# A change to a kernel

A Trainium2 kernel in raw Bass. Each change is traced through the code before it is run; then its result is given, and at the end why.

## The inputs

The reference program's inputs, by name, type and shape:

~~~text
x: float32 [100000, 32]
src: int32 [25000]
dst: int32 [25000]
edge_attr_10: float32 [25000, 10]
edge_attr_3: float32 [25000, 3]
edge_weight: float32 [25000]
L0_gnn_W1: float32 [10, 16]
L0_gnn_W2: float32 [16, 896]
L1_gnn_Wq: float32 [4, 32, 32]
L1_gnn_Wk: float32 [4, 32, 32]
L1_gnn_Wv: float32 [4, 32, 32]
L1_gnn_Wout: float32 [32, 32]
~~~

## The kernel

This version passes the check below. Parts that the changes do not touch are left out, as marked.

~~~python
import numpy as np
import concourse.bass as bass
from concourse import mybir
from contextlib import ExitStack
F32 = mybir.dt.float32
I32 = mybir.dt.int32
BF16 = mybir.dt.bfloat16
F16 = mybir.dt.float16
ALU = mybir.AluOpType
ACT = mybir.ActivationFunctionType
AX = mybir.AxisListType.X
P = 128
FEAT = 32
EMB = 10
HID = 16
MOUT = 8
# ... lines 17 to 22 stand in the diff
FAR = 1.0e30
STEP_FAR = 200.0
def build_gnn(nc, x, src, dst, attr10, attr3, weight, W1, W2, Wq, Wk, Wv, Wout, out):
    N = x.shape[0]
    E = src.shape[0]
    GA = 7
# ... lines 29 to 32 left out
    SC = 4 * MOUT
    VU = 2 * MOUT
    OG = 3 * MOUT
# ... lines 36 to 48 stand in the diff
    ND = NG
# ... lines 50 to 56 stand in the diff
    PAIRS = CT // 2
    assert NCHUNK * CT == T and CT % 2 == 0 and HALF <= P and 2 * T <= 512
# ... lines 59 to 62 left out
    SLICE1 = {g: d for d, g in enumerate(g for g in range(-1, NG) if g not in (2, 5, 8, 11, 14, 16, 17, 20, 22, 24, 25, 27))}
# ... lines 64 to 75 left out
    assert all(m in SLICE1 for m in MARKS[1:-1])
# ... lines 77 to 79 left out
    F1 = FEAT + 1
    ctx = ExitStack()
    with ctx:
        def sb(name, shape, dt=F32):
            return ctx.enter_context(nc.sbuf_tensor(name, shape, dt))
        def pb(name, cols=512):
            return ctx.enter_context(nc.psum_tensor(name, [P, cols], F32))
        def sem(name):
            return ctx.enter_context(nc.semaphore(name))
        def part(area, at, *dims, parts=P):
            n = int(np.prod(dims))
            v = area[0:parts, at:at + n]
            names = "abcd"[:len(dims)]
            return v.rearrange(f"p ({' '.join(names)}) -> p {' '.join(names)}", **dict(zip(names, dims))) \
                if len(dims) > 1 else v
# ... lines 95 to 117 left out
        agg = sb("agg_or_stacks", [P, T * FEAT])
        h1d_area = sb("h1d_or_products", [P, T * FEAT])
# ... lines 120 to 139 stand in the diff
        assert at <= T * FEAT
        hflat = hrow.rearrange("p t u c -> p (t u) c")
        assert ROW * 2 == UNITS * VU
        prod = part(h1d_area, 0, 2 * GA, HID, OG)
        at = 2 * GA * HID * OG
        msgT = part(h1d_area, at, FEAT, GA + 1)
# ... lines 146 to 154 left out
        hid = sb("hid", [P, 2, GA, HID])
# ... lines 156 to 159 left out
        at = 0
# ... lines 161 to 169 left out
        at = 0
# ... lines 171 to 198 left out
        whole_far = part(run_flat, at, 1)
        at += 1
# ... lines 201 to 209 stand in the diff
        dhi = sb("dst_steps_high", [P, T], F16)
        dlo = sb("dst_steps_low", [P, T], F16)
        one_col = sb("one_column", [P, 1], F16)
# ... lines 213 to 219 left out
        dsqr = sb("dsqr", [P, DR, FEAT])
        dstat = sb("dstat", [P, 4, DR])
# ... lines 222 to 233 stand in the diff
        stat_d = part(late, CT * P // 2, 4, T)
        fixrow = sb("fixrow", [P, FEAT])
# ... lines 236 to 244 left out
        at = 0
# ... lines 246 to 276 left out
        at = 0
        w2s = part(h1d_area, at, HID, OG, parts=SC)
        at += HID * OG
        w2d = part(h1d_area, at, HID, MOUT, parts=VU)
        at += HID * MOUT
        w2e = part(h1d_area, at, HID, MOUT, parts=VU)
# ... lines 283 to 298 stand in the diff
        small = pb("small")
        turn = [pb("turnA"), pb("turnB")]
        tens = [pb("tens0", 1024), pb("tens1", 1024)]
        sums = pb("sums")
        outs = sums[:, 0:GA * OUTS].rearrange("p (t o) -> p t o", o=OUTS)
        found_in = [sums, turn[1]]
# ... lines 305 to 307 left out
        at = 2 * T
# ... lines 309 to 326 left out
        s_prev = sem("dst_before_loaded")
        s_borders = sem("borders_loaded")
# ... lines 329 to 334 stand in the diff
        s_wTs = sem("turned_weights_on_sbuf")
# ... lines 336 to 340 left out
        s_id = sem("identity_ready")
# ... lines 342 to 358 left out
        s_var = sem("variance_summed")
# ... lines 360 to 367 stand in the diff
        s_tens = sem("tensor_product_ready")
        s_tfree = sem("tensor_product_read_by_vector")
        s_tact = sem("tensor_product_read_by_scalar")
        s_half = sem("first_tiles_halved")
        s_sumA = sem("first_tiles_summed")
        s_sumB = sem("outputs_summed")
# ... lines 374 to 383 left out
        s_hid = sem("hidden_ready")
# ... lines 385 to 443 left out
        def past(g, n):
            return g > n
        def fits(g):
            return g < NG
        def spread(ap, axis, dims):
            full = [slice(None)] * (len(ap.shape) + 1)
# ... lines 450 to 460 stand in the diff
            sp.wait_ge(s_pad, 1)
            edge_loads(sp, dst_i, dst, s_dst)
            edge_loads(sp, idx_s, src, s_src)
            sp.wait_ge(s_padf, 1)
            edge_loads(sp, unit.rearrange("p t c -> p (t c)"), attr3, s_feat)
            edge_loads(sp, wn, weight, s_feat)
            edge_loads(sp, emb.rearrange("p t c -> p (t c)"), attr10, s_feat)
            border = dst[0:(P - 1) * T].rearrange("(p n) -> p n", n=T)[:, T - 1:T]
            sp.dma_start(edge_i[1:P, 0:1], border, allow_slow_non_contiguous=True).then_inc(s_borders, 16)
            border = dst[T:(P - 1) * T].rearrange("(p n) -> p n", n=T)[:, 0:1]
            sp.dma_start(edge_i[0:P - 2, 1:2], border, allow_slow_non_contiguous=True).then_inc(s_borders, 16)
# ... lines 472 to 482 left out
            def load(d):
                n = rows_of(d)
                if d > 1:
                    sp.wait_ge(s_dout[d % 2], d // 2 * 16)
                sp.dma_start(xin[0:DP, d % 2, 0:n, :].rearrange("p r f -> p (r f)"), slice_of(xrows, d, n)
                             ).then_inc(s_xl[d % 2], 16)
                if n == DLAST:
                    sp.dma_start(xin[0:DREM, d % 2, DLAST, :], x[DP * RPP:N, :]).then_inc(s_xl[d % 2], 16)
            def store(d):
                n = rows_of(d)
                sp.wait_ge(s_ddone, d + 1)
                sp.dma_start(slice_of(orows, d, n), xin[0:DP, d % 2, 0:n, :].rearrange("p r f -> p (r f)")
                             ).then_inc(s_dout[d % 2], 16)
                if n == DLAST:
                    sp.dma_start(out[DP * RPP:N, :], xin[0:DREM, d % 2, DLAST, :]).then_inc(s_dout[d % 2], 16)
            def store_runs(i):
                a, b = MARKS[i] * GA, MARKS[i + 1] * GA
                sp.wait_ge(s_runc, MARKS[i + 1])
                sp.dma_start(rs_rows[:, a:b], run[:, a:b]).then_inc(s_rs, 16)
            load(0)
            load(1)
            sp.wait_ge(s_zero, 1)
            sp.dma_start(rs[NONE_ROW:NONE_ROW + P, :], zero_row).then_inc(s_zeroD, 16)
            sp.wait_ge(s_srcS, 1)
            for a in range(2):
                sp.dma_start(src_cols[a * HALF:(a + 1) * HALF, :], src_turned[:, a, :]).then_inc(s_srcD, 16)
            sp.wait_ge(s_srcD, 32)
            src_flat = src_cols.rearrange("(o t) e -> o (t e)", o=1)
            def spread_src(c):
                rows = src_flat[:, c * (CT * P):(c + 1) * (CT * P)]
# ... lines 513 to 523 stand in the diff
                if g in MARKS[1:]:
                    store_runs(MARKS.index(g) - 1)
            store_runs(len(MARKS) - 2)
            for c in range(1, C1 + 1):
                sp.wait_ge(s_S, c)
                spread_src(c)
                if c == 1:
                    sp.wait_ge(s_fixd, 16)
                    sp.dma_start(run[:, :, :], rs_rows).then_inc(s_back, 16)
# ... lines 533 to 538 left out
            for j in range(STEPS):
                if C1 + j + 1 < NCHUNK:
                    sp.wait_ge(s_S, C1 + j + 1)
# ... lines 542 to 546 left out
            sp.wait_ge(s_dout[0], 16 * (ND // 2))
            sp.wait_ge(s_dout[1], 16 * (ND // 2 + 1))
        @block.gpsimd
        def _(pool):
            nc.gpsimd.memset(ident[:], 0.0).then_inc(s_id0, 1)
            nc.gpsimd.iota(row_base[:], [[0, 1]], base=0, channel_multiplier=T).then_inc(s_base, 1)
            nc.gpsimd.iota(no_row_i[:], [[0, 1]], base=NONE_ROW, channel_multiplier=1).then_inc(s_base, 1)
            pool.wait_ge(s_id0, 1)
# ... lines 555 to 561 stand in the diff
                elif t == 11:
                    pool.wait_ge(s_w2p, 1)
                elif t == 12:
                    pool.wait_ge(s_cen, 1)
                elif t == 13:
                    pool.wait_ge(s_h, 1)
                elif t == 14:
# ... lines 569 to 576 stand in the diff
            pool.wait_ge(s_idx, 1)
# ... lines 578 to 621 left out
        def _(act):
# ... lines 623 to 641 left out
            nc.scalar.activation(length, length2, ACT.Sqrt).then_inc(s_vstd, 1)
            act.wait_ge(s_srcT, 1)
            nc.scalar.copy(src_turned, turn[1][0:HALF, 0:2 * P].rearrange("p (a e) -> p a e", a=2)).then_inc(s_srcS, 1)
            act.wait_ge(s_wT, 1)
            nc.scalar.copy(wqkvT, turn[0][0:FEAT, 0:3 * P].rearrange("p (a e) -> p a e", a=3)).then_inc(s_wTs, 1)
            act.wait_ge(s_gps, 1)
            nc.scalar.activation(gu[:, 0, :], sums[0:FEAT, 0:P], ACT.Copy, scale=float(FEAT) ** -0.5)
            nc.scalar.activation(gu[:, 1, :], sums[0:FEAT, P:2 * P], ACT.Copy,
                                 scale=1.0 / HEADS).then_inc(s_gsb, 1)
            act.wait_ge(s_gsb, 1)
            for t in range(4):
                rows = slice(t * FEAT, (t + 1) * FEAT)
                act.dma_start(gbd[rows, t, :], gu[:, 0, :]).then_inc(s_gbd, 16)
                act.dma_start(ubd[rows, t, :], gu[:, 1, :]).then_inc(s_gbd, 16)
            def square(n):
                act.wait_ge(s_cen, n + 1)
                nc.scalar.activation(sqr, cen, ACT.Square).then_inc(s_sq, 1)
# ... lines 659 to 666 stand in the diff
            def dense_deviation(d):
                act.wait_ge(s_dvar, d + 1)
                nc.scalar.activation(dstat[0:DP, 2, :], dstat[0:DP, 1, :], ACT.Sqrt, bias=eps[0:DP, 0:1],
                                     scale=1.0 / FEAT).then_inc(s_dstd, 1)
            def stage_emb(n):
                nc.scalar.copy(embB[:], cols(emb, n)).then_inc(s_embB, 1)
            def take_emb(n):
                act.wait_ge(s_embT, n + 1)
                nc.scalar.copy(embT[:], small[0:GA * EMB, 0:P]).then_inc(s_embS, 1)
            def hidden(n, b):
                act.wait_ge(s_hps, n + 1)
# ... lines 678 to 703 stand in the diff
                    act.wait_ge(s_run, g - 1)
                nc.scalar.copy(sameT[:, b, :, 1:], cols(same, g)[:, None, :].to_broadcast([P, FEAT, GA])
                               ).then_inc(s_same, 1)
            def gates(g):
                act.wait_ge(s_vmix, g + 1)
                nc.scalar.activation(gate[:, 0], outs[:, :, 0:VU], ACT.Tanh).then_inc(s_tanh, 1)
            def keep_run(g, b):
                act.wait_ge(s_run, g + 1)
                nc.scalar.copy(cols(run, g), runT[:, b, :, 1:].rearrange("p f t -> p t f")).then_inc(s_runc, 1)
            act.wait_ge(s_flags, 1)
            stage_emb(0)
# ... lines 715 to 723 stand in the diff
            square(1)
            turned(0, 0, range(2, NCH))
            deviation(1)
            dense_deviation(0)
            def group(k, b):
# ... lines 729 to 762 stand in the diff
            act.wait_ge(s_gbd, 16 * 8)
# ... lines 764 to 771 left out
            def compare(c, pairs):
                of = cols(bias_q, c, CT)
                to = cols(greater, c, CT)
                for i in pairs:
                    act.wait_ge(s_diff, c * PAIRS + (i + 1))
                    bank = found_in[i % 2]
                    for j in range(2):
                        t = 2 * i + j
                        last = nc.scalar.activation(below[:, t % 4], bank[:, j * T:(j + 1) * T], ACT.Sigmoid,
                                                    bias=of[:, t:t + 1], scale=256.0, accum_out=to[:, t:t + 1])
                    last.then_inc(s_cnt, 1)
# ... lines 783 to 791 left out
            def dst_deviation(j):
                act.wait_ge(s_dv, j + 1)
                nc.scalar.activation(cols(stat_d[:, 2, :], j, BW), cols(stat_d[:, 2, :], j, BW), ACT.Sqrt,
                                     bias=eps[:, 0:1], scale=1.0 / FEAT).then_inc(s_dd, 1)
# ... lines 796 to 810 left out
            def src_deviation(g):
                act.wait_ge(s_bv, g + 1)
                nc.scalar.activation(cols(stat_d[:, 3, :], g), cols(stat_d[:, 3, :], g), ACT.Sqrt, bias=eps[:, 0:1],
                                     scale=1.0 / FEAT).then_inc(s_bd, 1)
            def take_turned(g, b):
# ... lines 816 to 819 left out
                nc.scalar.copy(rowsT[0:3 * FEAT, b, 1, :], turn[0][0:3 * FEAT, 2 * P:4 * P]).then_inc(s_hdS, 1)
# ... lines 821 to 831 left out
            def first_segments(g, b):
                act.wait_ge(s_num, g + 1)
                for t in range(GA):
                    last = nc.scalar.activation(
                        head_rows[:, t, :], numer[:, b, :, 1 + t], ACT.Copy,
                        scale=last_of_first[:, g * GA + t:g * GA + t + 1])
                last.then_inc(s_hb, 1)
            def take_out(g):
                act.wait_ge(s_osum, g + 1)
                nc.scalar.copy(cols(aggr, g).rearrange("p t f -> p (t f)"), out_rows).then_inc(s_orow, 1)
                if fits(g + 1):
                    nc.scalar.copy(head_rows[:, GA, :], head_sum).then_inc(s_hkeep, 1)
# ... lines 844 to 870 left out
        def _(pe):
            pe.wait_ge(s_id, 2)
            pe.wait_ge(s_srcf, 1)
            for a in range(2):
                mm = nc.tensor.transpose(turn[1][0:HALF, a * P:(a + 1) * P], srcf[:, a * HALF:(a + 1) * HALF], ident[:])
            mm.then_inc(s_srcT, 1)
            pe.wait_ge(s_cross, 1)
            for a in range(3):
                mm = nc.tensor.transpose(small[0:FEAT, a * P:(a + 1) * P], crossing[:, a, :], ident[:])
            mm.then_inc(s_crossT, 1)
            pe.wait_ge(s_wl, 16 * N_LOADS)
            for a in range(3):
                mm = nc.tensor.transpose(turn[0][0:FEAT, a * P:(a + 1) * P], wqk[:, a, :], ident[:])
            mm.then_inc(s_wT, 1)
            pe.wait_ge(s_wTs, 1)
            for h in range(HEADS):
                w = slice(h * FEAT, (h + 1) * FEAT)
                nc.tensor.matmul(sums[0:FEAT, w], wqkvT[:, 0, w], wqkvT[:, 1, w], start=True, stop=True)
# ... lines 889 to 894 stand in the diff
            pe.wait_ge(s_feat, 16 * 9)
            pe.wait_ge(s_w2, 16 * N_STACKS)
            def turn_emb(n):
                pe.wait_ge(s_embB, n + 1)
                if past(n, 0):
# ... lines 900 to 902 left out
            def hidden_product(n):
                pe.wait_ge(s_embS, n + 1)
                if past(n, 0):
                    pe.wait_ge(s_hid, n)
                nc.tensor.matmul(small[:, P:P + GA * HID], embT[:], w1bd[:], start=True, stop=True).then_inc(s_hps, 1)
            def turn_units(n, b, chunks):
                pe.wait_ge(s_lo, n + 1)
# ... lines 910 to 922 stand in the diff
                        pe.wait_ge(s_tact, by_scalar)
# ... lines 924 to 937 stand in the diff
                                          terms[:, :, j, :], start=(j == 0), stop=(j == n - 1))
                return mm
            def sum_first(g):
                pe.wait_ge(s_half, g + 1)
# ... lines 942 to 952 stand in the diff
                product(g, b, 0)
# ... lines 954 to 977 stand in the diff
                group(k, 0)
# ... lines 979 to 983 left out
            def search(c, pairs):
                pe.wait_ge(s_S, c + 1)
                for i in pairs:
# ... lines 987 to 990 left out
                    bank = found_in[i % 2]
                    for j in range(2):
# ... lines 993 to 996 left out
                        mm = nc.tensor.matmul(bank[:, j * T:(j + 1) * T], of, dlo[:], start=False, stop=True)
                    mm.then_inc(s_diff, 1)
            def cross(n, done):
# ... lines 1000 to 1003 left out
                nc.tensor.transpose(small[0:n, P:2 * P], ends[:, 1, 0:n], ident[:]).then_inc(s_endT, 1)
                pe.wait_ge(s_carT, done + 1)
                nc.tensor.transpose(small[:, 2 * P:2 * P + n], carryT[0:n, 0, :], ident[0:n, 0:n])
                nc.tensor.transpose(small[:, 2 * P + FEAT:2 * P + FEAT + n], carryT[0:n, 1, :],
                                    ident[0:n, 0:n]).then_inc(s_car, 1)
# ... lines 1009 to 1016 left out
            def turn_rows(g):
# ... lines 1018 to 1020 left out
                for side, rows in enumerate((cols(h1d, g), cols(aggr, g))):
                    rows = rows.rearrange("p t f -> p (t f)")
                    nc.tensor.transpose(turn[0][:, side * P:(side + 1) * P], rows[:, 0:P], ident[:])
                    mm = nc.tensor.transpose(turn[0][0:3 * FEAT, (2 + side) * P:(3 + side) * P], rows[:, P:], ident[:])
                mm.then_inc(s_hdT, 1)
# ... lines 1026 to 1031 left out
            def query(g, b):
# ... lines 1033 to 1035 left out
                of_heads(tens[0], b, 0, gbd).then_inc(s_q, 1)
            def outputs(g, b):
                if past(g, 0):
                    pe.wait_ge(s_num, g)
                for n in (slice(0, HF // 2), slice(HF // 2, HF)):
                    nc.tensor.matmul(terms[:, n, 1:5].rearrange("p n t -> p t n"), rowsT[:, b, 0, P:],
                                     ubd[:, :, n], start=True, stop=True)
                    mm = nc.tensor.matmul(terms[:, n, 5:].rearrange("p n t -> p t n"), rowsT[0:3 * FEAT, b, 1, P:],
                                          ubd[0:3 * FEAT, 0:3, n], start=True, stop=True)
                mm.then_inc(s_y, 1)
# ... lines 1046 to 1078 left out
        def _(dve):
            v = nc.vector
            q = slice(96, P)
            v.memset(dst_i[q, TAIL:T], int(BIG))
            v.memset(idx_s[q, TAIL:T], 0).then_inc(s_pad, 1)
            v.memset(edge_i[:], -1)
            v.memset(unit[q, TAIL:T, :], 1.0)
# ... lines 1086 to 1091 stand in the diff
            v.memset(zero_row, 0.0).then_inc(s_zero, 1)
            dve.wait_ge(s_dst, 16 * 3)
            v.tensor_copy(dstf[:], dst_i)
# ... lines 1095 to 1100 stand in the diff
            v.memset(dstat[:], 1.0)
            v.memset(keepT[:], 0.0)
# ... lines 1103 to 1105 left out
            v.memset(wscale[0:SC], 1.5 ** 0.5 * PW_V)
# ... lines 1107 to 1116 left out
            v.tensor_reduce(length2, v3, AX, ALU.add).then_inc(s_vsq, 1)
# ... lines 1118 to 1162 left out
            v.tensor_tensor(unit, unit, spread(length2, 2, [P, T, 3]), ALU.mult)
            dve.wait_ge(s_wl, 16 * N_LOADS)
            v.tensor_scalar(w2s[:, :, 0:2 * MOUT], w2s[:, :, 0:2 * MOUT], PW_S, None, ALU.mult)
            v.tensor_scalar(w2s[:, :, 2 * MOUT:], w2s[:, :, 2 * MOUT:], wscale[0:SC, 0:1], None, ALU.mult)
            v.tensor_scalar(w2d, w2d, PW_V * 3.0 ** -0.5, None, ALU.mult)
# ... lines 1168 to 1181 stand in the diff
                dve.wait_ge(s_gath[n % LEAD1], (n // LEAD1 + 1) * (16 * NR))
                v.tensor_reduce(stat[:, 0, :], cols(xs, n).rearrange("p t s f -> p (t s) f"), AX, ALU.add)
            def centre(n):
                v.scalar_tensor_tensor(cen, cols(xs, n).rearrange("p t s f -> p (t s) f"), float(FEAT),
                                       spread(stat[:, 0, :], 2, [P, NR, FEAT]), ALU.mult, ALU.subtract
                                       ).then_inc(s_cen, 1)
            def variance(n):
                dve.wait_ge(s_sq, n + 1)
                v.tensor_reduce(stat[:, 1, :], sqr, AX, ALU.add).then_inc(s_var, 1)
            def normalize(n):
                dve.wait_ge(s_std, n + 1)
                v.reciprocal(stat[:, 3, :], stat[:, 2, :])
                v.drain()
                dve.wait_ge(s_pos, n + 1)
                ends_of = cen.rearrange("p (t s) f -> p t s f", s=2)
                scale_of = stat[:, 3, :].rearrange("p (t s) -> p t s", s=2)
# ... lines 1198 to 1223 stand in the diff
                    dve.wait_ge(s_hid, g + 1)
                v.tensor_tensor(
                    prod[:, 2 * t:2 * t + 2],
                    tens[(b + t) % 2][:, :].rearrange("p (a c) -> p a c", a=2)[:, :, 0:HID * OG].rearrange(
                        "p a (j o) -> p a j o", o=OG),
                    hid[:, b, t, :][:, None, :, None].to_broadcast([P, 2, HID, OG]), ALU.mult).then_inc(s_tfree, 1)
# ... lines 1230 to 1233 left out
            def dense_centre(d, dsum=dstat[0:DP, 0, :]):
                v.scalar_tensor_tensor(dcen[0:DP], xin[0:DP, d % 2], float(FEAT),
                                       spread(dsum, 2, [DP, DR, FEAT]),
                                       ALU.mult, ALU.subtract).then_inc(s_dcen, 1)
            def dense_variance(d):
                dve.wait_ge(s_dsq, d + 1)
                v.tensor_reduce(dstat[0:DP, 1, :], dsqr[0:DP], AX, ALU.add).then_inc(s_dvar, 1)
# ... lines 1241 to 1268 left out
            v.drain()
            v.tensor_scalar(dlo[:], dstep, 0.25, None, ALU.mult)
# ... lines 1271 to 1278 stand in the diff
            row_sums(0, 1)
            v.drain()
# ... lines 1281 to 1283 left out
            def outputs(g, b):
                dve.wait_ge(s_sumB, g + 1)
# ... lines 1286 to 1305 left out
            dve.wait_ge(s_w2, 16 * N_STACKS)
            dve.wait_ge(s_zeroD, 16)
            def group(k, b):
                g = k * 2 + b
                next1, next2 = fits(g + 1), fits(g + 2)
# ... lines 1311 to 1321 left out
                if next2:
                    centre(g + 2)
# ... lines 1324 to 1345 stand in the diff
                    dense_variance(SLICE1[g])
                multiply(g, b, 6)
# ... lines 1348 to 1356 left out
            def search_steps(c):
# ... lines 1358 to 1360 left out
                else:
                    dve.wait_ge(s_sumA, NG)
# ... lines 1363 to 1442 left out
            def dst_centre(j):
# ... lines 1444 to 1448 left out
                v.scalar_tensor_tensor(cols(h1d, j, BW), at, float(FEAT),
                                       spread(dst_sum, 2, [P, BW, FEAT]),
                                       ALU.mult, ALU.subtract).then_inc(s_dc, 1)
            def dst_variance(j):
                dve.wait_ge(s_dq, j + 1)
                v.tensor_reduce(cols(stat_d[:, 2, :], j, BW), cols(run, j, BW), AX, ALU.add).then_inc(s_dv, 1)
# ... lines 1455 to 1592 left out
            whole = first_run[:, T - 1:T]
# ... lines 1594 to 1639 left out
~~~

## The check

Each version is built for the chip and then run in the instruction-level simulator with its race detector on. The run must end, and the outputs must be finite and agree with the reference within bounds. A version can fail by a data race, a semaphore race, a deadlock, NaN or inf, wrong values, a read of memory that it has not written, or a refusal by the build. The simulator fills memory that was never written with NaN and refuses most reads of bytes that still belong to an earlier tile. The race detector takes semaphore waits and drains, with what follows from them, as order. Queue order serves between TensorE's matmuls and transposes, except in the row-tile case below; on another engine it does not order a compute instruction's write after an earlier compute instruction's read, whatever the distance. It also counts as data races, when nothing orders them, two engines on one PSUM bank and 32-partition quadrant, reads included; two matmuls from different row tiles of one tiling mode into one bank and quadrant; and two Pool instructions in which different Q7 cores both read or both write the same 16 partitions, the cores being counted from each operand's start partition. A wait on an engine's compute instruction covers its earlier compute instructions. Most reads of SBUF or PSUM bytes last written under another tensor's name are refused, padding included.

## Change 1, to the kernel above

~~~diff
--- before.py
+++ after.py
@@ -17,6 +17,8 @@
 HEADS = 4
 EPS = 1e-5
 TANH_GAIN = 1.593
+ROW_GAIN = 4096.0
+W2_TOP = 16384.0
 PW_S = 0.17677669529663687
 PW_V = 0.25
 BIG = float(1 << 20)
@@ -36,13 +38,17 @@
     OUTS = 2 * OG
     ROW = FEAT + MOUT
     NR = 2 * GA
-    SLOTS = 6
+    SLOTS = 3
     UNITS = 5
-    KU = SLOTS * VU
-    TACT = 3
-    NDV = GA - 1
+    KU = 2 * SLOTS * VU
+    TURNS = 3
+    BY_ACT = (2, 5)
+    BY_DVE = tuple(t for t in range(GA) if t not in BY_ACT)
+    NDV = len(BY_DVE)
+    NACT = len(BY_ACT)
+    FIRST = 3
     CH = 7
-    NCH = UNITS * GA // CH
+    NCH = TURNS * GA // CH
     DP = 124
     RPP = N // DP
     DR = -(-RPP // NG)
@@ -50,7 +56,7 @@
     DLAST = RPP - (ND - 1) * DR
     DREM = N - DP * RPP
     assert 0 < TAIL <= T and NG % 2 == 0 and GA % 2 == 1 and NCH % 2 == 1 and T % GA == 0 and 0 < DLAST < DR and DREM <= DP and HEADS == 4
-    assert N <= 4 * 25600 and UNITS * GA == CH * NCH
+    assert N <= 4 * 25600 and TURNS * GA == CH * NCH and TURNS * 2 == UNITS + 1
     HALF = T // 2
     CT = 14
     NCHUNK = T // CT
@@ -120,20 +126,22 @@
         run_flat = run[:, :, :].rearrange("p t f -> p (t f)")
         aggr = part(agg, 0, T, FEAT)
         h1d = part(h1d_area, 0, T, FEAT)
-        turned_area = sb("stack_turned", [P, UNITS * GA, P], BF16)
+        turned_area = sb("stack_turned", [P, 2 * HEADS * F1 * (GA + 1)])
         at = 0
-        stack = part(agg, at, SLOTS * NR * ROW // 2).bitcast(BF16).rearrange("p (n s c) -> p n s c", s=SLOTS, c=VU)
-        at += SLOTS * NR * ROW // 2
-        stackT = [part(agg, at, UNITS * GA * P // 2, parts=KU).bitcast(BF16).rearrange("c (u e) -> c u e", e=P),
-                  turned_area[0:KU]]
-        at += UNITS * GA * P // 2
+        n = (GA * UNITS + 1) * SLOTS * VU // 2
+        stack = part(agg, at, n).bitcast(F16)
+        slots = stack[:, 0:GA * UNITS * SLOTS * VU].rearrange("p (n s c) -> p n s c", s=SLOTS, c=VU)
+        at += n
+        n = TURNS * GA * P // 2
+        assert n <= 2 * HEADS * F1 * (GA + 1)
+        stackT = [part(agg, at, n, parts=KU).bitcast(F16).rearrange("c (u e) -> c u e", e=P),
+                  part(turned_area, 0, n, parts=KU).bitcast(F16).rearrange("c (u e) -> c u e", e=P)]
+        at += n
         cen = part(agg, at, NR, FEAT)
         at += NR * FEAT
         sqr = part(agg, at, NR, FEAT)
         at += NR * FEAT
         hrow = part(agg, at, GA, UNITS, VU)
-        at += NR * ROW
-        rest = part(agg, at, UNITS * GA, VU)
         at += NR * ROW
         vprod = part(agg, at, GA, VU, 3)
         at += NR * MOUT * 3
@@ -201,9 +209,9 @@
         end_rows = part(run_flat, at, 2, HEADS, FEAT)
         at += 2 * HEADS * FEAT
         assert at <= T * FEAT
-        numer = part(turned_area[:, :, :].rearrange("p u e -> p (u e)").bitcast(F32), 0, 2, HEADS * F1, GA + 1)
+        numer = part(turned_area, 0, 2, HEADS * F1, GA + 1)
         late = sb("halves_or_steps", [P, CT * P // 2 + 4 * T])
-        first_half = part(late, 0, 2 * TACT, HID // 2, OG)
+        first_half = part(late, 0, 2 * FIRST, HID // 2, OG)
         vb = sb("src_everywhere", [P, CT * P])
         steps = part(late, 0, CT * P // 2).bitcast(F16)
         below = sb("below", [P, 4, T], BF16)
@@ -222,12 +230,18 @@
         hprod = part(dcen[:, :, :].rearrange("p r f -> p (r f)"), 0, GA, HEADS, FEAT)
         heads_out = part(dsqr[:, :, :].rearrange("p r f -> p (r f)"), 0, HEADS, GA, FEAT)
         ident = sb("ident", [P, P])
-        identb = sb("identb", [P, P], BF16)
+        identh = sb("identh", [P, P], F16)
         eps = sb("eps", [P, 1])
         wscale = sb("wscale", [P, 1])
+        eps_row = sb("eps_of_rows", [P, 1])
+        hid_gain = sb("gain_of_hidden", [P, 1])
+        wmax = sb("w2_largest", [SC, 4])
+        wgain = sb("w2_gain", [SC, 1])
+        wtop = sb("w2_largest_of_all", [1, 1])
+        ones_row = sb("ones_row", [1, P])
         w1bd = sb("w1bd", [GA * EMB, GA * HID])
-        w_s = sb("w2_scalar_stacks", [KU, 2, HID, OG], BF16)
-        w_v = sb("w2_vector_stack", [KU, HID, MOUT], BF16)
+        w_s = sb("w2_of_scalars", [KU, HID, OG], F16)
+        w_v = sb("w2_of_vectors", [KU, HID, 2 * MOUT], F16)
         gbd = sb("gbd", [P, 4, P])
         ubd = sb("ubd", [P, 4, P])
         stat = sb("stat", [P, 4, NR])
@@ -283,16 +297,12 @@
         at += HID * MOUT
         w2v = part(h1d_area, at, HID, MOUT, parts=VU)
         at += HID * MOUT
-        w2s_rest = part(h1d_area, at, HID, OG, parts=SC)
-        at += HID * OG
-        w2v_rest = part(h1d_area, at, HID, MOUT, parts=VU)
-        at += HID * MOUT
-        w2s_part = part(h1d_area, at, 3 * HID * OG // 2, parts=SC).bitcast(BF16).rearrange(
-            "p (a j o) -> p a j o", a=3, o=OG)
-        at += 3 * HID * OG // 2
-        w2v_part = part(h1d_area, at, 3 * HID * MOUT // 2, parts=VU).bitcast(BF16).rearrange(
-            "p (a j o) -> p a j o", a=3, o=MOUT)
-        at += 3 * HID * MOUT // 2
+        w2s_part = part(h1d_area, at, 2 * HID * OG // 2, parts=SC).bitcast(F16).rearrange(
+            "p (a j o) -> p a j o", a=2, o=OG)
+        at += 2 * HID * OG // 2
+        w2v_part = part(h1d_area, at, 2 * HID * MOUT // 2, parts=VU).bitcast(F16).rearrange(
+            "p (a j o) -> p a j o", a=2, o=MOUT)
+        at += 2 * HID * MOUT // 2
         zero_row = part(h1d_area, at, FEAT)
         at += FEAT
         assert at <= 2 * GA * HID * OG
@@ -329,6 +339,10 @@
         s_feat = sem("edge_features_loaded")
         s_wz = sem("weight_buffers_zeroed")
         s_wl = sem("weights_loaded")
+        s_wmax = sem("w2_largest_ready")
+        s_wmaxT = sem("w2_largest_turned")
+        s_wtop = sem("w2_largest_of_all_ready")
+        s_wall = sem("w2_largest_spread")
         s_w2p = sem("w2_parts_ready")
         s_w2 = sem("w2_stacks_loaded")
         s_wT = sem("attention_weights_turned")
@@ -360,8 +374,6 @@
         s_std = sem("deviation_ready")
         s_h = sem("normalized_rows_ready")
         s_hi = sem("first_parts_ready")
-        s_r1 = sem("first_rests_ready")
-        s_mid = sem("second_parts_ready")
         s_lo = sem("stacks_ready")
         s_turn = sem("units_turned")
         s_turned = sem("turned_units_on_sbuf")
@@ -450,11 +462,11 @@
             full[axis] = None
             return ap[tuple(full)].to_broadcast(dims)
         def tile_read(g, t):
-            if t == TACT:
-                return None, g + 1
-            return g * NDV + ((t if t < TACT else t - 1) + 1), None
+            if t in BY_ACT:
+                return None, g * NACT + (BY_ACT.index(t) + 1)
+            return g * NDV + (BY_DVE.index(t) + 1), None
         N_LOADS = 2 * 3 + 2 + GA + 3 + 1
-        N_STACKS = 3 * SLOTS
+        N_STACKS = 4 * SLOTS
         rs_rows = rs[0:P * T, :].rearrange("(p t) f -> p t f", p=P)
         @block.sync
         def _(sp):
@@ -513,11 +525,11 @@
                 sp.dma_start(vb[:, :], rows.to_broadcast([P, CT * P])).then_inc(s_vb, 16)
             spread_src(0)
             sp.wait_ge(s_w2p, 1)
-            for place, which in enumerate((0, 0, 1, 1, 2, 0)):
-                rows = slice(place * VU, (place + 1) * VU)
+            for place, which in enumerate((0, 1, 0)):
                 for u in range(2):
-                    sp.dma_start(w_s[rows, u, :, :], w2s_part[u * VU:(u + 1) * VU, which]).then_inc(s_w2, 16)
-                sp.dma_start(w_v[rows, :, :], w2v_part[:, which]).then_inc(s_w2, 16)
+                    rows = slice((u * SLOTS + place) * VU, (u * SLOTS + place + 1) * VU)
+                    sp.dma_start(w_s[rows, :, :], w2s_part[u * VU:(u + 1) * VU, which]).then_inc(s_w2, 16)
+                    sp.dma_start(w_v[rows, :, u * MOUT:(u + 1) * MOUT], w2v_part[:, which]).then_inc(s_w2, 16)
             for g, d in SLICE1.items():
                 store(d)
                 load(d + 2)
@@ -555,7 +567,7 @@
             nc.gpsimd.affine_select(out=ident[:], in_=ident[:], compare_op=ALU.not_equal, fill=1.0, base=0,
                                     pattern=[[-1, P]], channel_multiplier=1).then_inc(s_id, 1)
             pool.wait_ge(s_id, 1)
-            nc.gpsimd.tensor_copy(identb[:], ident[:]).then_inc(s_id, 1)
+            nc.gpsimd.tensor_copy(identh[:], ident[:]).then_inc(s_id, 1)
             def paced(t):
                 if t == 10:
                     pool.wait_ge(s_gsb, 1)
@@ -569,8 +581,10 @@
                     pool.wait_ge(s_hi, 1)
                 elif t == 15:
                     pool.wait_ge(s_lo, 1)
-                elif 15 < t < 20:
+                elif 15 < t < 19:
                     pool.wait_ge(s_turned, t - 15)
+                elif t == 19:
+                    pool.wait_ge(s_tens, 1)
                 elif t >= 20:
                     pool.wait_ge(s_tens, max(t - AHEAD + 1, (3 * (t - 19) + 3) // 4))
             pool.wait_ge(s_src, 16 * 3)
@@ -659,8 +673,8 @@
                 nc.scalar.activation(cen, cen, ACT.Relu).then_inc(s_pos, 1)
             def deviation(n):
                 act.wait_ge(s_var, n + 1)
-                nc.scalar.activation(stat[:, 2, :], stat[:, 1, :], ACT.Sqrt, bias=eps[:, 0:1],
-                                     scale=1.0 / FEAT).then_inc(s_std, 1)
+                nc.scalar.activation(stat[:, 2, :], stat[:, 1, :], ACT.Sqrt, bias=eps_row[:, 0:1],
+                                     scale=1.0 / (FEAT * ROW_GAIN ** 2)).then_inc(s_std, 1)
             def dense_square(d):
                 act.wait_ge(s_dcen, d + 1)
                 nc.scalar.activation(dsqr[0:DP], dcen[0:DP], ACT.Square).then_inc(s_dsq, 1)
@@ -678,26 +692,26 @@
                 if past(n, 1):
                     act.wait_ge(s_tfree, (n - 1) * NDV)
                 nc.scalar.activation(hid[:, b].rearrange("p t j -> p (t j)"), small[:, P:P + GA * HID], ACT.Relu,
-                                     scale=2.0 ** 0.5 / (4 * EMB ** 0.5)).then_inc(s_hid, 1)
+                                     scale=hid_gain[:, 0:1]).then_inc(s_hid, 1)
             def first_parts(n):
                 act.wait_ge(s_h, n + 1)
-                nc.scalar.copy(stack[:, :, 0:SLOTS:2, :], spread(hflat, 2, [P, UNITS * GA, 3, VU])).then_inc(s_hi, 1)
-            def second_parts(n):
-                act.wait_ge(s_r1, n + 1)
-                nc.scalar.copy(stack[:, :, 1:4:2, :], spread(rest, 2, [P, UNITS * GA, 2, VU])).then_inc(s_mid, 1)
+                nc.scalar.copy(slots[:, :, 0:2, :], spread(hflat, 2, [P, UNITS * GA, 2, VU])).then_inc(s_hi, 1)
             def turned(n, b, chunks):
                 for c in chunks:
                     act.wait_ge(s_turn, n * NCH + (c + 1))
                     nc.scalar.copy(stackT[b][:, c * CH:(c + 1) * CH, :].rearrange("c u e -> c (u e)"),
-                                   turn[(b + c) % 2][0:KU, :].bitcast(BF16)[:, 0:CH * P]).then_inc(s_turned, 1)
-            def multiply(g, b):
-                act.wait_ge(s_tens, g * GA + (TACT + 1))
-                if past(g, 0):
-                    act.wait_ge(s_sumB, g)
-                bank = tens[(b + TACT) % 2][:, :].rearrange("p (a c) -> p a c", a=2)
+                                   turn[(b + c) % 2][0:KU, :].bitcast(F16)[:, 0:CH * P]).then_inc(s_turned, 1)
+            def multiply(g, b, t):
+                act.wait_ge(s_tens, g * GA + (t + 1))
+                if past(g, 0):
+                    if t < FIRST:
+                        act.wait_ge(s_half, g)
+                    else:
+                        act.wait_ge(s_sumB, g)
+                bank = tens[(b + t) % 2][:, :].rearrange("p (a c) -> p a c", a=2)
                 for j in range(HID):
-                    last = nc.scalar.activation(prod[:, 2 * TACT:2 * TACT + 2, j, :], bank[:, :, j * OG:(j + 1) * OG],
-                                                ACT.Copy, scale=hid[:, b, TACT, j:j + 1])
+                    last = nc.scalar.activation(prod[:, 2 * t:2 * t + 2, j, :], bank[:, :, j * OG:(j + 1) * OG],
+                                                ACT.Copy, scale=hid[:, b, t, j:j + 1])
                 last.then_inc(s_tact, 1)
             def flags(g, b):
                 if past(g, 1):
@@ -715,9 +729,9 @@
             square(0)
             deviation(0)
             first_parts(0)
-            second_parts(0)
             take_emb(0)
             stage_emb(1)
+            act.wait_ge(s_w2p, 1)
             hidden(0, 0)
             turned(0, 0, range(2))
             dense_square(0)
@@ -729,34 +743,32 @@
                 g = k * 2 + b
                 next1, next2 = fits(g + 1), fits(g + 2)
                 if next1:
+                    take_emb(g + 1)
                     first_parts(g + 1)
-                    take_emb(g + 1)
-                    second_parts(g + 1)
                 if next2:
                     stage_emb(g + 2)
-                if past(g, 0):
-                    gates(g - 1)
-                multiply(g, b)
+                multiply(g, b, BY_ACT[0])
                 if next2:
                     square(g + 2)
                 if g in SLICE1:
                     dense_square(SLICE1[g])
+                if past(g, 0):
+                    gates(g - 1)
                 if next1:
                     hidden(g + 1, 1 - b)
-                    turned(g + 1, 1 - b, range(2))
+                    turned(g + 1, 1 - b, range(1))
+                multiply(g, b, BY_ACT[1])
+                if next1:
+                    turned(g + 1, 1 - b, range(1, 2))
                 if next2:
                     deviation(g + 2)
                 if g in SLICE1:
                     dense_deviation(SLICE1[g])
-                if next1:
-                    turned(g + 1, 1 - b, range(2, 3))
                 if past(g, 0):
                     keep_run(g - 1, 1 - b)
-                if next1:
-                    turned(g + 1, 1 - b, range(3, 4))
                 flags(g, b)
                 if next1:
-                    turned(g + 1, 1 - b, range(4, NCH))
+                    turned(g + 1, 1 - b, range(2, NCH))
             group(0, 0)
             act.wait_ge(s_free0, 1)
             act.wait_ge(s_srcD, 32)
@@ -889,6 +901,11 @@
                 mm = nc.tensor.matmul(sums[0:FEAT, P + h * FEAT:P + (h + 1) * FEAT], wqkvT[:, 2, w], wout,
                                       start=True, stop=True)
             mm.then_inc(s_gps, 1)
+            pe.wait_ge(s_wmax, 1)
+            nc.tensor.transpose(small[0:1, 3 * P:3 * P + SC], wmax[:, 0:1], ident[0:SC, 0:SC]).then_inc(s_wmaxT, 1)
+            pe.wait_ge(s_wtop, 1)
+            nc.tensor.matmul(small[:, 3 * P + SC:3 * P + SC + 1], ones_row[:], wtop[:], start=True, stop=True
+                             ).then_inc(s_wall, 1)
             pe.wait_ge(s_flags, 1)
             pe.wait_ge(s_gsb, 1)
             pe.wait_ge(s_srcS, 1)
@@ -910,13 +927,14 @@
                 for c in chunks:
                     if past(n, 0) or c > 1:
                         pe.wait_ge(s_turned, n * NCH + (c - 1))
-                    bank = turn[(b + c) % 2][0:KU, :].bitcast(BF16)
+                    bank = turn[(b + c) % 2][0:KU, :].bitcast(F16)
                     for i in range(CH):
-                        mm = nc.tensor.transpose(bank[:, i * P:(i + 1) * P],
-                                                 stack[:, c * CH + i].rearrange("p s c -> p (s c)"), identb[:])
+                        t, u = divmod(c * CH + i, TURNS)
+                        at = (t * UNITS + 2 * u) * SLOTS * VU
+                        mm = nc.tensor.transpose(bank[:, i * P:(i + 1) * P], stack[:, at:at + KU], identh[:])
                     mm.then_inc(s_turn, 1)
             def product(g, b, t):
-                pe.wait_ge(s_turned, g * NCH + ((UNITS * t + UNITS - 1) // CH + 1))
+                pe.wait_ge(s_turned, g * NCH + ((TURNS * t + TURNS - 1) // CH + 1))
                 if past(g, 0) or t > 1:
                     by_vector, by_scalar = tile_read(g, t - 2) if t > 1 else tile_read(g - 1, t - 2 + GA)
                     if by_vector is None:
@@ -924,14 +942,12 @@
                     else:
                         pe.wait_ge(s_tfree, by_vector)
                 bank = tens[(b + t) % 2]
-                for i, u in enumerate((0, UNITS - 1)):
-                    nc.tensor.matmul(bank[:, 0:HID * OG], stackT[b][:, UNITS * t + u, :],
-                                     w_s[:, i].rearrange("c j o -> c (j o)"), start=(i == 0), stop=(i == 1))
+                nc.tensor.matmul(bank[:, 0:HID * OG], stackT[b][:, TURNS * t, :], w_s[:].rearrange("c j o -> c (j o)"),
+                                 start=True, stop=True)
                 vec = bank[:, 512:512 + HID * OG].rearrange("p (j o) -> p j o", o=OG)
-                for k in range(3):
-                    mm = nc.tensor.matmul(vec[:, :, k * MOUT:(k + 1) * MOUT], stackT[b][:, UNITS * t + 1 + k, :], w_v[:],
-                                          start=True, stop=True)
-                mm.then_inc(s_tens, 1)
+                nc.tensor.matmul(vec[:, :, 0:2 * MOUT], stackT[b][:, TURNS * t + 1, :], w_v[:], start=True, stop=True)
+                nc.tensor.matmul(vec[:, :, 2 * MOUT:], stackT[b][0:KU // 2, TURNS * t + 2, :],
+                                 w_v[0:KU // 2, :, 0:MOUT], start=True, stop=True).then_inc(s_tens, 1)
             def sum_tiles(terms, n, a, b):
                 for j in range(n):
                     mm = nc.tensor.matmul(sums[:, a * OUTS:b * OUTS].rearrange("p (c o) -> p c o", o=OG), ident[:],
@@ -942,11 +958,11 @@
                 if past(g, 0):
                     pe.wait_ge(s_tanh, g)
                     pe.wait_ge(s_vmix, g)
-                sum_tiles(first_half, HID // 2, 0, TACT).then_inc(s_sumA, 1)
+                sum_tiles(first_half, HID // 2, 0, FIRST).then_inc(s_sumA, 1)
             def sum_rest(g):
                 pe.wait_ge(s_tfree, (g + 1) * NDV)
-                pe.wait_ge(s_tact, g + 1)
-                sum_tiles(prod[:, 2 * TACT:], HID, TACT, GA).then_inc(s_sumB, 1)
+                pe.wait_ge(s_tact, (g + 1) * NACT)
+                sum_tiles(prod[:, 2 * FIRST:], HID, FIRST, GA).then_inc(s_sumB, 1)
             def group(k, b):
                 g = k * 2 + b
                 more = fits(g + 1)
@@ -954,24 +970,24 @@
                 product(g, b, 1)
                 if more:
                     turn_emb(g + 1)
-                turn_units(g, b, range(2, 4))
+                product(g, b, 2)
                 if past(g, 0):
                     sum_first(g - 1)
-                turn_units(g, b, range(4, NCH))
-                product(g, b, 2)
-                if past(g, 0):
                     sum_rest(g - 1)
                 product(g, b, 3)
                 if more:
                     hidden_product(g + 1)
+                    turn_units(g + 1, 1 - b, range(1))
                 product(g, b, 4)
+                if more:
+                    turn_units(g + 1, 1 - b, range(1, 2))
                 product(g, b, 5)
                 if more:
-                    turn_units(g + 1, 1 - b, range(2))
+                    turn_units(g + 1, 1 - b, range(2, NCH))
                 product(g, b, 6)
             turn_emb(0)
             hidden_product(0)
-            turn_units(0, 0, range(2))
+            turn_units(0, 0, range(NCH))
             group(0, 0)
             group(0, 1)
             for k in range(1, NP - 1):
@@ -1086,6 +1102,7 @@
             v.memset(wn[q, TAIL:T], 0.0)
             v.memset(emb[q, TAIL:T, :], 0.0)
             v.memset(dprev_i, 0).then_inc(s_padf, 1)
+            v.memset(w_v[:], 0.0)
             v.memset(w1bd[:], 0.0)
             v.memset(ubd[:], 0.0)
             v.memset(gbd[:], 0.0).then_inc(s_wz, 1)
@@ -1095,6 +1112,8 @@
             v.drain()
             v.tensor_scalar(idx_d[:], dstf[:], float(N - 1), None, ALU.min).then_inc(s_idx, 1)
             v.memset(eps[:], EPS * FEAT * FEAT)
+            v.memset(eps_row[:], EPS * FEAT * FEAT / ROW_GAIN ** 2)
+            v.memset(ones_row[:], 1.0)
             v.memset(one_col[:], 1.0)
             v.memset(same[:], 0.0)
             v.memset(stat[:], 1.0)
@@ -1168,14 +1187,34 @@
             v.drain()
             v.scalar_tensor_tensor(w2v, w2e, -PW_V * 6.0 ** -0.5, w2d, ALU.mult, ALU.add)
             v.drain()
-            for which in range(3):
-                for whole, left, parts in ((w2s, w2s_rest, w2s_part), (w2v, w2v_rest, w2v_part)):
-                    v.tensor_copy(parts[:, which], whole if which == 0 else left)
-                v.drain()
-                for whole, left, parts in ((w2s, w2s_rest, w2s_part), (w2v, w2v_rest, w2v_part)):
-                    if which < 2:
-                        v.tensor_tensor(left, whole if which == 0 else left, parts[:, which], ALU.subtract)
-                v.drain()
+            v.memset(wmax[:, 2:4], 0.0)
+            v.tensor_reduce(wmax[:, 0:1], w2s.rearrange("p j o -> p (j o)"), AX, ALU.max)
+            v.tensor_reduce(wmax[:, 1:2], w2s.rearrange("p j o -> p (j o)"), AX, ALU.min)
+            v.drain()
+            v.tensor_reduce(wmax[0:VU, 2:3], w2v.rearrange("p j o -> p (j o)"), AX, ALU.max)
+            v.tensor_reduce(wmax[0:VU, 3:4], w2v.rearrange("p j o -> p (j o)"), AX, ALU.min)
+            v.drain()
+            v.scalar_tensor_tensor(wmax[:, 0:2], wmax[:, 1::2], -1.0, wmax[:, 0::2], ALU.mult, ALU.max)
+            v.drain()
+            v.tensor_tensor(wmax[:, 0:1], wmax[:, 0:1], wmax[:, 1:2], ALU.max)
+            v.drain().then_inc(s_wmax, 1)
+            dve.wait_ge(s_wmaxT, 1)
+            v.tensor_reduce(wtop[:], small[0:1, 3 * P:3 * P + SC], AX, ALU.max)
+            v.drain().then_inc(s_wtop, 1)
+            dve.wait_ge(s_wall, 1)
+            v.tensor_scalar(hid_gain[:], small[:, 3 * P + SC:3 * P + SC + 1], 1e-30, 1.0 / W2_TOP, ALU.max, ALU.mult)
+            v.drain()
+            v.reciprocal(wgain[:], hid_gain[0:SC])
+            v.drain()
+            v.tensor_scalar(hid_gain[:], hid_gain[:], 2.0 ** 0.5 / (4 * EMB ** 0.5 * ROW_GAIN), None, ALU.mult)
+            v.tensor_scalar(w2s, w2s, wgain[:, 0:1], None, ALU.mult)
+            v.tensor_scalar(w2v, w2v, wgain[0:VU, 0:1], None, ALU.mult)
+            v.drain()
+            for whole, parts in ((w2s, w2s_part), (w2v, w2v_part)):
+                v.tensor_copy(parts[:, 0], whole)
+            v.drain()
+            for whole, parts in ((w2s, w2s_part), (w2v, w2v_part)):
+                v.tensor_tensor(parts[:, 1], whole, parts[:, 0], ALU.subtract)
             v.drain().then_inc(s_w2p, 1)
             def row_sums(k, b):
                 n = k * 2 + b
@@ -1198,26 +1237,24 @@
                 v.tensor_tensor(hrow[:, :, 0, :].rearrange("p t (s u) -> p t s u", s=2), ends_of[:, :, :, 0:MOUT],
                                 spread(scale_of, 3, [P, GA, 2, MOUT]), ALU.mult)
                 for s in range(2):
-                    v.tensor_tensor(hrow[:, :, 1:4, s * MOUT:(s + 1) * MOUT].rearrange("p t k u -> p t u k"),
+                    v.tensor_tensor(hrow[:, :, 2:5, s * MOUT:(s + 1) * MOUT].rearrange("p t k u -> p t u k"),
                                     ends_of[:, :, s, MOUT:].rearrange("p t (u k) -> p t u k", k=3),
                                     scale_of[:, :, s][:, :, None, None].to_broadcast([P, GA, MOUT, 3]), ALU.mult)
                 v.drain()
-                v.tensor_tensor(vprod, hrow[:, :, 1:4, :].rearrange("p t k c -> p t c k"),
+                v.tensor_tensor(vprod, hrow[:, :, 2:5, :].rearrange("p t k c -> p t c k"),
                                 spread(cols(unit, n), 2, [P, GA, VU, 3]), ALU.mult)
                 v.drain()
-                v.tensor_reduce(hrow[:, :, 4, :], vprod, AX, ALU.add).then_inc(s_h, 1)
-            def first_rest(n):
+                v.tensor_reduce(hrow[:, :, 1, :], vprod, AX, ALU.add).then_inc(s_h, 1)
+            def second_part(n):
                 dve.wait_ge(s_hi, n + 1)
-                v.tensor_tensor(rest, hflat, stack[:, :, 0, :], ALU.subtract).then_inc(s_r1, 1)
-            def third_part(n):
-                dve.wait_ge(s_mid, n + 1)
-                v.tensor_tensor(stack[:, :, SLOTS - 1, :], rest, stack[:, :, 1, :], ALU.subtract).then_inc(s_lo, 1)
+                v.tensor_tensor(slots[:, :, 2, :], hflat, slots[:, :, 0, :], ALU.subtract).then_inc(s_lo, 1)
             def halve(g):
                 v.drain()
                 if past(g, 0):
                     dve.wait_ge(s_sumA, g)
-                v.tensor_tensor(first_half, prod[:, 0:2 * TACT, 0:HID // 2, :],
-                                prod[:, 0:2 * TACT, HID // 2:, :], ALU.add).then_inc(s_half, 1)
+                dve.wait_ge(s_tact, g * NACT + 1)
+                v.tensor_tensor(first_half, prod[:, 0:2 * FIRST, 0:HID // 2, :],
+                                prod[:, 0:2 * FIRST, HID // 2:, :], ALU.add).then_inc(s_half, 1)
             def multiply(g, b, t):
                 dve.wait_ge(s_tens, g * GA + (t + 1))
                 if t == 0:
@@ -1271,8 +1308,7 @@
             v.drain().then_inc(s_free0, 1)
             variance(0)
             normalize(0)
-            first_rest(0)
-            third_part(0)
+            second_part(0)
             dense_sums(0)
             v.drain()
             dense_centre(0)
@@ -1324,22 +1360,17 @@
                 if g in SLICE1:
                     dense_sums(SLICE1[g])
                 if next1:
-                    first_rest(g + 1)
+                    second_part(g + 1)
                 if g in SLICE1:
                     v.drain()
                     dense_centre(SLICE1[g])
-                multiply(g, b, 2)
                 if past(g, 0):
                     outputs(g - 1, 1 - b)
+                multiply(g, b, 3)
                 halve(g)
-                if next1:
-                    third_part(g + 1)
+                multiply(g, b, 4)
                 if past(g, 0):
                     messages(g - 1, 1 - b)
-                if past(g, 0):
-                    dve.wait_ge(s_sumB, g)
-                multiply(g, b, 4)
-                multiply(g, b, 5)
                 if next2:
                     variance(g + 2)
                 if g in SLICE1:
~~~

### Trace

1. Hunks in order.
- Constants: ROW_GAIN 4096, W2_TOP 16384. SLOTS=3, VU=16, KU=96, TURNS=3, NCH=3, BY_ACT=(2,5), BY_DVE=(0,1,3,4,6), NDV=5, NACT=2, FIRST=3.
- Areas in `agg`: `stack` is now F16 with one extra unit, `rest` goes. `turned_area` becomes F32.
- New tiles: `identh`, `eps_row`, `hid_gain`, `wmax`, `wgain`, `wtop`, `ones_row`; `w_s` and `w_v` are reshaped.
- Semaphores: `s_wmax`, `s_wmaxT`, `s_wtop`, `s_wall` added; `s_r1`, `s_mid` removed.
- SP: 12 stack loads. Pool: pacing at t=19.
- ACT: two tiles multiplied, reordered turns. PE: a scale exchange in `small`, paired units, three matmuls per tile.
- DVE: largest weight and gain, two-part split, new multiply order.

2. Sizes. `stack` takes (35+1)*48/2 = 864 words, `stackT[0]` 3*7*128/2 = 1344, `cen` and `sqr` 448 each, `hrow` 560, `vprod` 336: 4000 words. NG exceeds 27 by SLICE1, so T is at least 196 and T*FEAT at least 6272. `turned_area` holds 2112 words and `numer` needs 2*132*8 = 2112. SBUF falls by 512 B there and 768 B in `w_s`, and grows by 256 B in `w_v`, 512 B in `ones_row` and a few small tiles. Space closes.

3. Weight rows. `(u * SLOTS + place) * VU` gives 0,16,32 for u=0 and 48,64,80 for u=1, so all 96 rows of `w_s` are loaded, as parts hi, lo, hi. The slots hold hi, hi, lo, giving hi*hi, hi*lo, lo*hi. In `w_v` each u fills 8 of 16 columns, and `v.memset(w_v[:], 0.0)` fills the rest; that memset is ordered by the drain behind `s_w2p`. 3*2*2 = 12 loads equals `4 * SLOTS`. Units are now scalars, dot, three vector components; `hrow[:, :, 2:5]` and `hrow[:, :, 1]` agree with the matmuls.

4. Scale exchange. Could DVE and PE wait on each other? DVE raises `s_wmax` by a drain, PE transposes [32,1] to `small[0:1, 384:416]`, DVE reduces, PE broadcasts with K=1 into column 416, DVE reads. Each new DVE access waits for PE, and PE's next write waits for the next DVE drain. PE's later `turn_emb(0)` stands behind `s_w2`, which follows `s_w2p`. The earlier PE waits `s_srcf` and `s_cross` have producers in omitted lines; nothing printed makes a cycle. Columns 384 onward miss the crossing data in 0:384.

5. Values. `wmax[:, 1::2]` times -1 against `wmax[:, 0::2]` gives largest magnitudes. Parts reach at most 16384, and rows about sqrt(32)*4096 = 23170, both within F16. `hid_gain` holds top/16384, is inverted into `wgain`, and after a drain is multiplied by the old constant over 4096, so both gains cancel. `eps_row` and `scale=1.0 / (FEAT * ROW_GAIN ** 2)` divide the deviation by 4096 consistently. `act.wait_ge(s_w2p, 1)` precedes the first `hidden`.

6. The transpose operand: `at = (t * UNITS + 2 * u) * SLOTS * VU`, then `stack[:, at:at + KU]`. First: t=0,u=0 gives 0:96. Middle: t=3,u=2 gives (15+4)*48 = 912 to 1008, unit 19 and unit 20, the next tile's scalars, written. Last: t=6,u=2 gives 34*48 = 1632 to 1728. Unit 34 ends at 1680. Who writes 1680:1728?
`first_parts` writes `slots[:, :, 0:2, :]` and `second_part` writes `slots[:, :, 2, :]`; `slots` stops at `GA * UNITS * SLOTS * VU` = 1680. No added memset names `stack`. The 48 elements are words 840:864 of `agg`; `stackT[0]` begins at word 864.

7. Could setup data have been there? ACT runs `group(0, 0)`, then `act.wait_ge(s_free0, 1)` and `act.wait_ge(s_srcD, 32)`, before the next group, whose `keep_run` first writes `run`. That placement suggests the setup tensors share `run`. `stackT[0]`, in `agg`, is written by `turned(0, 0, range(2))` well before that wait. Omitted lines hold other area definitions, so a write there cannot be excluded, but no printed line makes one. Before the change, the old stack filled its area exactly (35*6*16 = 3360), so it gave no reason for a memset.

8. Does the pad matter to results? The transpose puts it in rows 48:96 of turned unit 20, and the matmul for that unit takes `stackT[b][0:KU // 2, ...]`, rows 0:48. The output values therefore escape it. The read itself happens all the same, in chunk 2 of `turn_units(0, 0, range(NCH))`, and ACT copies rows 0:KU, NaN included, to `stackT`.

9. PE and ACT orders. `product` waits for chunk (3t+2)//7+1: 1,1,2,2,3,3,3, right for units 3t to 3t+2. `tile_read` maps t=2,5 to ACT counts 2g+1, 2g+2 and t=0,1,3,4,6 to DVE counts 5g+1 to 5g+5. `turn_units(g+1)` chunk 2 waits for the copy of chunk 0, which ACT makes before its tile 5. PE issues product 5 before that turn, so no circle appears.

10. Reuse of `prod`. The removed `dve.wait_ge(s_sumB, g)` is replaced by the same wait in `outputs(g - 1, ...)`, now before `multiply(g, b, 3)`. ACT tile 2 waits `s_half >= g`, tile 5 waits `s_sumB >= g`. `halve` waits `s_tact >= 2g+1`. For DVE tile 0 of group 1, product(1,0) follows product(0,6), which waited for tile 4, issued after `halve`; closed.

11. Reuse of `hid`: `hidden(g+1)` overwrites what ACT read in tile 5 of group g-1; product(g,0) waited `s_tact` 2g and ACT's tile 2 waited on a later product. `stack` rewrites follow ACT's `s_turn` waits for all three chunks.

12. Matmul form. Two vector matmuls and one scalar matmul each start at row 0; K=96 and K=48 write disjoint columns with start set. By the Trainium skill's PSUM page, `first_mm` clears bits, not data, so the earlier columns survive.

13. Weighing. Semaphore counts, scaling and layouts close. What stays open is the 48-element tail that the last transpose of every group reads and no printed line writes. It is met in the first group on any schedule. The forecast is a read of never-written memory; its uncertainty is an unseen writer of those words.

Verdict before the run: it reads memory that it has not written, or goes out of bounds (chance of passing: 35 in 100).

### Result

The version produced NaN or inf.

~~~text
NonfiniteError: turnA has 6144 nan elements, 7.142857142857142%
~~~

## Trying a fix

Steps 6 and 8 of the trace found this fault. The 6144 NaN elements are the 48 tail columns times 128 edges. They are 7.142857142857142% of 86016, the 96 rows by 7 * 128 columns of `turnA` that ACT reads for chunk 2. A repair must write that tail before PE reads it.

~~~diff
--- before.py
+++ after.py
@@ -1309,4 +1309,6 @@
             variance(0)
             normalize(0)
+            dve.wait_ge(s_hi, 1)
+            v.memset(stack[:, GA * UNITS * SLOTS * VU:], 0.0)
             second_part(0)
             dense_sums(0)
~~~

`turn_units` waits for `s_lo`, which `second_part(0)` raises behind the memset, so the first read of the tail finds zeros. The two slot writers never reach it, so it stays zero through the groups. The added wait repeats one in `second_part` and cannot close a new cycle. No space is added. The remaining risk is a fault the NaN hid, such as a race on the bank `small` or wrong values late in the run. Chance of passing: 77 in 100.

The patched version passed the check.

The run confirms that the tail lacked a writer; the patched version was not run on a chip. The patch cures the unwritten read and gives up nothing of the change. Its added wait adds no order, since `second_part(0)` opens with the same one. "A repair must write that tail" is too strong: ending the last slice at column 1680 avoids the read too. "It stays zero through the groups" guesses at left-out lines.

## Why change 1 failed

The check fills memory that was never written with NaN, and a transpose reads its whole slice, whatever part the products take later. Space set aside in `n` does not count as a write: every column of that slice that ACT then copies out of `turnA` needs a writer.

By the code, only the checker objects (chip: not run).

In the earlier kernel each transpose took exactly one unit of `stack`, and the 35 units, all written, filled the area, so no slice could pass the last written column.

The trace in hindsight. The forecast had the right cause, but the simulator reported it as NaN in `turnA` where step 13 expected "a read of never-written memory" to be the complaint.

Steps 6 and 8 decided the case, and both hold.

Step 7 rested on left-out lines, with "a write there cannot be excluded"; a NaN in every one of the tail's elements shows that no earlier write covered them.

The patched version supports steps 9 to 12 in the simulator only.

To carry over. When a change widens or regroups the slices that an instruction reads, compute the last slice's end against what is written, and either give the padding a writer or end the slice before it, even if the results later skip it.
